# A change to a kernel

A Trainium2 kernel in Tile. Each change is traced through the code before it is run; then its result is given, and at the end why.

## The inputs

From the reference program:

~~~python
kernel_name = 'mk_cond_resid_d2_seqx_r2_b4e9fa'
~~~

The reference program's inputs, by name, type and shape:

~~~text
x: float32 [8, 512, 512]
cond_256: float32 [8, 128]
mask_SxS_bk1: bool [512, 512]
L0_cond_Wq: float32 [512, 512]
L0_cond_Wk: float32 [512, 512]
L0_cond_Wv: float32 [512, 512]
L0_cond_Wo: float32 [512, 512]
L0_cond_rms_scale: float32 [512]
L0_cond_Wc: float32 [1024, 128]
L0_cond_bc: float32 [1024]
L1_cond_q_right: float32 [4, 128]
L1_cond_spectral_gate: float32 [1, 1, 1, 128]
~~~

## The kernel

This version passes the check below.

~~~python
from contextlib import ExitStack
import concourse.bass as bass
import concourse.tile as tile
from concourse import mybir
from concourse._compat import with_exitstack
F32 = mybir.dt.float32
FR = mybir.dt.float32r
I32 = mybir.dt.int32
U8 = mybir.dt.uint8
AF = mybir.ActivationFunctionType
ALU = mybir.AluOpType
AX = mybir.AxisListType
PSUM = bass.MemoryType.PSUM
DRAM = bass.MemoryType.DRAM
B, S, E, P = 8, 512, 512, 128
H, D = 16, 32
NC = E // P
KL = 128
K0 = S - KL
SCALE = D ** -0.5
NEG = -1.0e30
def f32(ap):
    return ap.bitcast(F32)
def small_constants(nc, new, sb, ps, params, wb, mod, nm):
    cond, rms, wc, bc, qr, gate = params
    condT = sb.tile([P, B], F32, name="condT")
    nc.sync.dma_start(condT, cond)
    wcT = new("qh", "wcT", F32, (P, 2 * E))
    nc.sync.dma_start(wcT, wc)
    bcT = sb.tile([P, 8], F32, name="bcT")
    nc.sync.dma_start(bcT, bc)
    rmsT = sb.tile([P, NC], F32, name="rmsT")
    nc.sync.dma_start(rmsT, rms)
    qrT = sb.tile([P, 4], F32, name="qrT")
    nc.sync.dma_start(qrT, qr)
    gateT = sb.tile([P, 1], F32, name="gateT")
    nc.sync.dma_start(gateT, gate)
    sl = sb.tile([P, B], F32, name="sl")
    nc.scalar.activation(sl, condT, AF.Exp, scale=-1.0)
    nc.vector.tensor_scalar_add(sl, sl, 1.0)
    nc.vector.reciprocal(sl, sl)
    nc.vector.tensor_mul(sl, sl, condT)
    pm = ps.tile([P, 8, B], F32, name="pm", tag="pp")
    for j in range(8):
        nc.tensor.matmul(pm[:, j, :], wcT[:, j * P:(j + 1) * P], sl, start=True, stop=True)
    nc.vector.tensor_tensor(mod, pm, bcT.unsqueeze(2).to_broadcast([P, 8, B]), ALU.add)
    nc.vector.tensor_scalar(wb, mod[:, 4:8, :], -1.0, -1.0, ALU.mult, ALU.add)
    nc.vector.tensor_tensor(wb, wb, rmsT.unsqueeze(2).to_broadcast([P, NC, B]), ALU.mult)
    sq = sb.tile([P, B], F32, name="sqq")
    nn = sb.tile([P, 2], F32, name="nn")
    nc.vector.tensor_mul(sq, condT, condT)
    nc.vector.tensor_reduce(nn[:, 0:1], sq, AX.X, ALU.add)
    sq2 = sb.tile([P, 4], F32, name="sq2")
    nc.vector.tensor_mul(sq2, qrT, qrT)
    nc.vector.tensor_reduce(nn[:, 1:2], sq2, AX.X, ALU.add)
    nc.vector.tensor_scalar_add(nn, nn, 1.0e-8)
    rn = sb.tile([P, 2], F32, name="rn")
    tn = sb.tile([P, 2], F32, name="tn")
    nc.scalar.activation(rn, nn, AF.Ln)
    nc.scalar.activation(rn, rn, AF.Exp, scale=-0.5)
    for _ in range(2):
        nc.vector.tensor_mul(tn, rn, rn)
        nc.vector.tensor_mul(tn, tn, nn)
        nc.vector.tensor_scalar(tn, tn, -0.5, 1.5, ALU.mult, ALU.add)
        nc.vector.tensor_mul(rn, rn, tn)
    ql = sb.tile([P, 2, 4], F32, name="ql4")
    qq = sb.tile([P, 2, 4], F32, name="qr4")
    nc.vector.tensor_scalar(ql[:, 0, :], condT[:, 0:4], rn[:, 0:1], None, ALU.mult)
    nc.vector.tensor_scalar(ql[:, 1, :], ql[:, 0, :], -1.0, None, ALU.mult)
    nc.vector.tensor_scalar(qq[:, 0, :], qrT, rn[:, 1:2], None, ALU.mult)
    nc.vector.tensor_scalar(qq[:, 0, :], qq[:, 0, :], gateT, None, ALU.mult)
    nc.vector.tensor_scalar(qq[:, 1, :], qq[:, 0, :], -1.0, None, ALU.mult)
    left = [[(0, 0), (1, 1), (2, 1), (3, 1)], [(1, 0), (0, 0), (3, 1), (2, 0)],
            [(2, 0), (3, 0), (0, 0), (1, 1)], [(3, 0), (2, 1), (1, 0), (0, 0)]]
    right = [[(0, 0), (1, 0), (2, 0), (3, 0)], [(1, 1), (0, 0), (3, 1), (2, 0)],
             [(2, 1), (3, 0), (0, 0), (1, 1)], [(3, 1), (2, 1), (1, 0), (0, 0)]]
    lm = sb.tile([P, 4, 4], F32, name="lm")
    rm = sb.tile([P, 4, 4], F32, name="rm")
    for i in range(4):
        for j in range(4):
            c, s = left[i][j]
            nc.vector.tensor_copy(lm[:, i, j:j + 1], ql[:, s, c:c + 1])
            c, s = right[i][j]
            nc.vector.tensor_copy(rm[:, i, j:j + 1], qq[:, s, c:c + 1])
    tm = sb.tile([P, 4, 4], F32, name="tm")
    for k in range(4):
        dst = nm if k == 0 else tm
        nc.vector.tensor_tensor(dst, lm[:, :, k:k + 1].to_broadcast([P, 4, 4]),
                                rm[:, k:k + 1, :].to_broadcast([P, 4, 4]), ALU.mult)
        if k:
            nc.vector.tensor_add(nm, nm, tm)
    for i in range(4):
        nc.vector.tensor_scalar_add(nm[:, i, i:i + 1], nm[:, i, i:i + 1], 1.0)
@with_exitstack
def tile_kernel(ctx, tc, xT, xk, cond, mask, wq, wk, wv, wo, rms, wc, bc, qr, gate, cst, hot, yT):
    nc = tc.nc
    nc.scalar.preload_act_table_set("natural_log_exp_and_others")
    cs = ctx.enter_context(tc.tile_pool(name="cs", bufs=1))
    fi = cs.tile([1, 1], I32, name="fi")
    consts = cs.tile([P, 2 * P + 1], F32, name="consts")
    nc.sync.dma_start(consts, cst)
    ident, iota = consts[:, 0:P], consts[:, P:2 * P + 1]
    ones = cs.tile([P, P], F32, name="ones")
    nc.vector.memset(ones, 1.0)
    eps = cs.tile([P, 1], F32, name="eps")
    nc.vector.memset(eps, 1.0e-6)
    wb = cs.tile([P, NC, B], F32, name="wb")
    mod = cs.tile([P, 8, B], F32, name="mod")
    nm = cs.tile([P, 4, 4], F32, name="nm")
    shared = (ident, ones, eps, wb, mod, nm)
    params = (cond, rms, wc, bc, qr, gate)
    narrow_path(tc, xT, xk, mask, wq, wk, wv, wo, iota, hot, params, yT, shared, fi)
    wide = nc.values_load(fi[0:1, 0:1], min_val=0, max_val=1 << 26)
    with tc.If(wide > 0):
        wide_path(tc, xT, mask, wq, wk, wv, wo, yT, shared)
def read_mask(nc, new, sb, ps, mask, iota, ident, ones, fi, sel, deadb):
    m0 = new("mt", "m0", U8)
    mc = sb.tile([P, 1], U8, name="mc")
    nc.sync.dma_start(m0[:, K0:S], mask[0:1, K0:S].to_broadcast([P, KL]))
    nc.sync.dma_start(mc, mask[0:1, K0:S].rearrange("o t -> t o"))
    m0f = new("nw2", "m0f")
    nc.vector.tensor_copy(deadb, m0[:, K0:S])
    livec = sb.tile([P, 1], F32, name="livec")
    nc.vector.tensor_copy(livec, mc)
    fl = sb.tile([P, 4], F32, name="fl")
    nc.vector.tensor_reduce(fl[:, 2:3], deadb, AX.X, ALU.min)
    nc.vector.tensor_scalar(deadb, deadb, fl[:, 2:3], None, ALU.subtract)
    nc.vector.tensor_scalar(livec, livec, fl[:, 2:3], -1.0, ALU.subtract, ALU.mult)
    nc.vector.tensor_scalar(livec, livec, 1.0, None, ALU.add)
    lv = new("nw", "lv", F32, (P, KL))
    nc.vector.tensor_scalar(lv, deadb, -1.0, 1.0, ALU.mult, ALU.add)
    nc.vector.tensor_mul(lv, lv, iota[:, 0:P])
    nc.vector.tensor_reduce(fl[:, 3:4], lv, AX.X, ALU.max)
    oh = sb.tile([P, 1], F32, name="oh")
    nc.vector.tensor_mul(oh, livec, iota[:, P:P + 1])
    nc.vector.tensor_tensor(oh, oh, fl[:, 3:4], ALU.is_equal)
    nc.vector.tensor_scalar(sel, ident, livec, None, ALU.mult)
    nc.vector.scalar_tensor_tensor(sel, deadb, oh, sel, ALU.mult, ALU.add)
    def flag():
        mk = new("nw2", "mk", U8, (P, NC, S))
        nc.sync.dma_start(mk, mask.rearrange("(c p) t -> p c t", p=P))
        nc.sync.dma_start(m0[:, 0:K0], mask[0:1, 0:K0].to_broadcast([P, K0]))
        nc.vector.tensor_copy(m0f[:, 0:K0], m0[:, 0:K0])
        nc.vector.tensor_reduce(fl[:, 1:2], m0f[:, 0:K0], AX.X, ALU.add)
        nc.vector.tensor_scalar(fl[:, 2:3], fl[:, 2:3], float(K0), None, ALU.add)
        nc.vector.tensor_tensor(fl[:, 2:3], fl[:, 2:3], fl[:, 1:2], ALU.subtract)
        for c in range(NC):
            df = new("nw", f"df{c}")
            nc.vector.tensor_tensor(df, mk[:, c, :], m0, ALU.not_equal)
            nc.vector.tensor_reduce(fl[:, 0:1], df, AX.X, ALU.add)
            nc.vector.tensor_add(fl[:, 2:3], fl[:, 2:3], fl[:, 0:1])
        pf = ps.tile([1, 1], F32, name="pf", tag="pp")
        nc.tensor.matmul(pf, fl[:, 2:3], ones[:, 0:1], start=True, stop=True)
        nc.vector.tensor_copy(fi, pf)
    return flag
def finish_rstd(nc, ps, ssq, v, r, ones, eps, eng):
    pss = ps.tile([P, S], F32, name="pss", tag="pp")
    nc.tensor.matmul(pss, ones, ssq, start=True, stop=True)
    nc.scalar.activation(v, pss, AF.Identity, bias=eps, scale=1.0 / E)
    nc.scalar.activation(r, v, AF.Ln)
    nc.scalar.activation(r, r, AF.Exp, scale=-0.5)
    eng.tensor_tensor(v, v, r, ALU.mult)
    eng.tensor_tensor(v, v, r, ALU.mult)
    eng.tensor_scalar(v, v, -0.5, 1.5, ALU.mult, ALU.add)
    eng.tensor_tensor(r, r, v, ALU.mult)
def finish_x1(nc, o, r, x, b, c, wb, mod):
    nc.vector.tensor_tensor(o, o, r, ALU.mult)
    nc.scalar.activation(o, o, AF.Identity, bias=mod[:, c, b:b + 1], scale=wb[:, c, b:b + 1])
    nc.gpsimd.tensor_tensor(o, o, x, ALU.add)
def finish_y(nc, y, x1, b, i, nm, yT):
    nc.scalar.activation(y, x1[0], AF.Copy, scale=nm[:, i, 0:1])
    for j in range(1, NC):
        nc.vector.scalar_tensor_tensor(y, x1[j], nm[:, i, j:j + 1], y, ALU.mult, ALU.add)
    nc.sync.dma_start(yT[b, :, i, :], y)
def narrow_path(tc, xT, xk, mask, wq, wk, wv, wo, iota, hot, params, yT, shared, fi):
    nc = tc.nc
    ident, ones, eps, wb, mod, nm = shared
    with ExitStack() as ctx:
        keep = ctx.enter_context(tc.tile_pool(name="keep", bufs=1))
        sb = ctx.enter_context(tc.tile_pool(name="sb", bufs=1))
        dr = ctx.enter_context(tc.tile_pool(name="dr", bufs=1, space=DRAM))
        ps = ctx.enter_context(tc.tile_pool(name="ps", bufs=2, space=PSUM))
        BUFS = {"raw": 2, "a": 12, "wq": 16, "qh": 2, "ql": 1, "xh": 6, "xl": 6, "o": 8, "p": 6, "y": 2,
                "nw": 2, "nw2": 2, "v": 2, "xres": 1, "mt": 1, "mx": 2, "ss": 1, "rstd": 1}
        def new(tag, name, dt=F32, shape=(P, S)):
            return sb.tile(list(shape), dt, name=name, tag=tag, bufs=BUFS[tag])
        qst = [keep.tile([P, 4, 2, S], FR, name=f"qst{i}") for i in range(2)]
        kst = [keep.tile([P, 4, 2, KL], FR, name=f"kst{i}") for i in range(2)]
        kbd = [keep.tile([P, 2, 4, KL], FR, name=f"kbd{i}") for i in range(2)]
        sel = keep.tile([P, P], F32, name="sel")
        deadb = keep.tile([P, KL], F32, name="deadb")
        kd = [dr.tile([B, 2, P, 2, KL], F32, name=f"kd{i}") for i in range(2)]
        vd = dr.tile([B, P, E], F32, name="vd")
        split = {}
        flag = read_mask(nc, new, keep, ps, mask, iota, ident, ones, fi, sel, deadb)
        def load_split(key, w, tag, engs):
            split[key] = ([], [])
            for c in range(NC):
                if c % 2 == 0:
                    raw = new("raw", f"raw_{key}{c}", F32, (P, 2, E))
                    nc.sync.dma_start(raw, w[:, c:c + 2, :])
                h = new(tag, f"{key}h{c}", FR)
                l = new(tag, f"{key}l{c}", FR)
                nc.scalar.copy(h, raw[:, c % 2, :])
                engs[c % len(engs)].tensor_tensor(l, raw[:, c % 2, :], f32(h), ALU.subtract)
                split[key][0].append(h)
                split[key][1].append(l)
        GB = 4
        xr = {}
        xks = {}
        def load_xk(g):
            for i in range(GB):
                xr[g, i] = new("o", f"xr{g}{i}")
                nc.sync.dma_start(xr[g, i], xk[g * GB + i])
        def gather(g):
            for e in range(NC):
                h = new("xh", f"xkh{g}{e}", FR, (P, GB, KL))
                l = new("xl", f"xkl{g}{e}", FR, (P, GB, KL))
                pg = ps.tile([P, GB, KL], F32, name=f"pg{g}{e}", tag="pp")
                for i in range(GB):
                    nc.tensor.matmul(pg[:, i, :], xr[g, i][:, e * P:(e + 1) * P], sel, start=True, stop=True)
                nc.scalar.copy(h, pg)
                nc.vector.tensor_tensor(l, pg, f32(h), ALU.subtract)
                xks[g, e] = (h, l)
        def passes(key, x, e):
            (h, l), (xh, xl) = (split[key][0][e], split[key][1][e]), x
            return (h, xh), (l, xh), (h, xl)
        def key_chunk(g, c):
            if True:
                pk = ps.tile([P, GB, KL], F32, name=f"pk{g}{c}", tag="pm" if c % 2 else "ps")
                for e in range(NC):
                    for n, (w, x) in enumerate(passes("k", xks[g, e], e)):
                        nc.tensor.matmul(pk, w[:, c * P:(c + 1) * P], x,
                                         start=(e == 0 and n == 0), stop=(e == NC - 1 and n == 2))
                kh = new("p", f"kh{g}{c}", FR, (P, GB, KL))
                kl = new("p", f"kl{g}{c}", FR, (P, GB, KL))
                nc.scalar.copy(kh, pk)
                nc.vector.tensor_tensor(kl, pk, f32(kh), ALU.subtract)
                for n, t in enumerate((kh, kl)):
                    nc.sync.dma_start(kd[n][g * GB:(g + 1) * GB, c // 2, :, c % 2, :].rearrange("b p t -> p b t"), f32(t))
        def value_part(g, i):
            if True:
                pv = ps.tile([P, E], F32, name=f"pv{g}{i}", tag="pp")
                for e in range(NC):
                    for n, (w, x) in enumerate(passes("v", xks[g, e], e)):
                        nc.tensor.matmul(pv, x[:, i, :], w,
                                         start=(e == 0 and n == 0), stop=(e == NC - 1 and n == 2))
                vs = new("y", f"vs{g}{i}")
                nc.scalar.copy(vs, pv)
                nc.sync.dma_start(vd[g * GB + i], vs)
        load_xk(0)
        load_split("k", wk, "a", [nc.gpsimd, nc.vector])
        gather(0)
        for c in range(NC):
            key_chunk(0, c)
        load_split("v", wv, "wq", [nc.gpsimd, nc.vector])
        for i in range(GB):
            value_part(0, i)
        load_xk(1)
        hotf = new("qh", "hotf", F32, (8, 8 * KL))
        hotr = new("qh", "hotr", FR, (8, 8 * KL))
        biasr = new("rstd", "biasr", FR, (1, KL))
        nc.sync.dma_start(hotf, hot)
        nc.scalar.copy(hotr, hotf)
        nc.scalar.activation(biasr, deadb[0:1, :], AF.Copy, scale=NEG)
        for i in range(2):
            nc.gpsimd.memset(f32(kbd[i]), 0.0)
            nc.sync.dma_start(f32(qst[i][104:105]).rearrange("p h c (k t) -> p (h c k) t", t=P),
                              ones[0:1, :].unsqueeze(1).to_broadcast([1, 8 * NC, P]))
            nc.sync.dma_start(f32(kst[i][96:104]).rearrange("p h c k -> p (h c k)"), f32(hotr))
            nc.sync.dma_start(f32(kst[i][104:105]).rearrange("p h c k -> p (h c) k"),
                              f32(biasr).unsqueeze(1).to_broadcast([1, 8, KL]))
        gather(1)
        load_split("q", wq, "wq", [nc.gpsimd, nc.vector])
        NS = B * NC
        x_split, q_pair, q_max, p_of, v_of, a_of, o_of, ssum, x_res, rs = {}, {}, {}, {}, {}, {}, {}, {}, {}, {}
        po_of = {}
        def split_x(b, e0):
            raw = new("raw", f"xraw{b}_{e0}", F32, (P, 2, S))
            nc.sync.dma_start(raw, xT[b, :, e0:e0 + 2, :])
            for e in (e0, e0 + 1):
                early = b == 0 and e0
                h = new("a" if early else "xh", f"xh{b}_{e}", FR)
                l = new("a" if early else "xl", f"xl{b}_{e}", FR)
                nc.scalar.copy(h, raw[:, e - e0, :])
                nc.gpsimd.tensor_tensor(l, raw[:, e - e0, :], f32(h), ALU.subtract)
                x_split[b, e] = (h, l)
        def load_keys(p):
            b, i = p // 2, p % 2
            for n, src in enumerate((0, 0, 1)):
                nc.sync.dma_start(f32(kst[i][32 * n:32 * n + 32]).rearrange("d h c t -> d h (c t)"),
                                  kd[src][b, i].rearrange("(h d) c t -> d h (c t)", d=D))
        def load_diagonals(p):
            b, i = p // 2, p % 2
            for h in range(4):
                nc.sync.dma_start(f32(kbd[i][32 * h:32 * h + 32, :, h, :]), kd[0][b, i, 32 * h:32 * h + 32])
        def load_values(b):
            v_of[b] = new("v", f"v{b}")
            nc.sync.dma_start(v_of[b], vd[b])
        def q_ops(g):
            b, c = divmod(g, NC)
            p, cc = divmod(g, 2)
            if cc == 0:
                q_pair[p] = (new("qh", f"qh{p}", FR, (P, 2, S)), new("ql", f"ql{p}", FR, (P, 2, S)))
            pq = ps.tile([P, S], F32, name=f"pq{g}", tag="pp")
            def mm(e, n):
                w, x = passes("q", x_split[b, e], e)[n]
                nc.tensor.matmul(pq, w[:, c * P:(c + 1) * P], x,
                                 start=(e == 0 and n == 0), stop=(e == NC - 1 and n == 2))
            def end():
                qh, ql = q_pair[p]
                nc.scalar.copy(qh[:, cc, :], pq)
                nc.vector.tensor_tensor(ql[:, cc, :], pq, f32(qh[:, cc, :]), ALU.subtract)
            return [lambda e=e, n=n: mm(e, n) for e in range(NC) for n in range(3)] + [end]
        def stack_q(p):
            qh, ql = q_pair[p]
            for n, t in enumerate((qh, ql, qh)):
                for h in range(4):
                    nc.sync.dma_start(f32(qst[p % 2][32 * n:32 * n + 32, h, :, :]), f32(t[32 * h:32 * h + 32, :, :]))
        def max_ops(g):
            p, cc = divmod(g, 2)
            if cc == 0:
                q_max[p] = new("mx", f"mx{p}", F32, (P, NC, 4, 2))
            mx = q_max[p]
            def one(sc):
                pm = ps.tile([P, 4, KL], F32, name=f"pm{g}_{sc}", tag="pm")
                nc.tensor.matmul(pm, q_pair[p][0][:, cc, sc * P:(sc + 1) * P], kbd[p % 2][:, cc, :, :],
                                 start=True, stop=True)
                nc.vector.tensor_reduce(mx[:, sc, :, cc], pm, AX.X, ALU.max)
            return [lambda sc=sc: one(sc) for sc in range(NC)]
        def stack_max(p):
            mx = q_max[p]
            pt = ps.tile([8, S], F32, name=f"pt{p}", tag="pm")
            for sc in range(NC):
                nc.tensor.transpose(pt[:, sc * P:(sc + 1) * P], mx[:, sc].rearrange("p h c -> p (h c)"), ident)
            mt = new("mt", f"mt{p}", FR, (8, S))
            nc.scalar.copy(mt, pt)
            nc.sync.dma_start(f32(qst[p % 2][96:104]).rearrange("p h c s -> p (h c) s"),
                              f32(mt).unsqueeze(1).to_broadcast([8, 8, S]))
        def st_ops(g):
            p, cc = divmod(g, 2)
            p_of[g] = []
            def one(h):
                pst = ps.tile([P, S], F32, name=f"pst{g}_{h}", tag="ps")
                nc.tensor.matmul(pst, kst[p % 2][0:105, h, cc, :], qst[p % 2][0:105, h, cc, :],
                                 start=True, stop=True)
                pr = new("p", f"p{g}_{h}")
                nc.scalar.activation(pr, pst, AF.Exp, scale=SCALE)
                p_of[g].append(pr)
            return [lambda h=h: one(h) for h in range(4)]
        def av(g):
            b, c = divmod(g, NC)
            pav = ps.tile([P, S], F32, name=f"pav{g}", tag="pav", bufs=1)
            psm = ps.tile([P, S], F32, name=f"psm{g}", tag="psm", bufs=1)
            for h in (3, 2, 1, 0):
                nc.tensor.matmul(psm[32 * h:32 * h + 32, :], ones[:, 0:32], p_of[g][h], start=True, stop=True,
                                 tile_position=(0, 32 * h))
            for h in (3, 2, 1, 0):
                nc.tensor.matmul(pav[32 * h:32 * h + 32, :], v_of[b][:, c * P + 32 * h:c * P + 32 * h + 32],
                                 p_of[g][h], start=True, stop=True, tile_position=(0, 32 * h))
            r = new("nw", f"r{g}")
            t = new("nw2", f"t{g}")
            nc.scalar.activation(r, psm, AF.Ln)
            nc.scalar.activation(r, r, AF.Exp, scale=-1.0)
            nc.vector.tensor_tensor(t, psm, r, ALU.mult)
            nc.vector.scalar_tensor_tensor(r, t, 2.0, r, ALU.subtract, ALU.mult)
            nc.vector.tensor_tensor(t, pav, r, ALU.mult)
            ah = new("a", f"ah{g}", FR)
            al = new("a", f"al{g}", FR)
            nc.gpsimd.tensor_scalar(ah, t, 1.0, 0.0, ALU.mult, ALU.add)
            nc.gpsimd.tensor_tensor(al, t, f32(ah), ALU.subtract)
            a_of[g] = (ah, al)
        def wo_mm(b, oc, e, n):
            if (b, oc) not in po_of:
                tag = "pp" if b < B - 1 or oc > 1 else "pm"
                po_of[b, oc] = ps.tile([P, S], F32, name=f"po{b}_{oc}", tag=tag)
            w, a = passes("o", a_of[b * NC + e], e)[n]
            nc.tensor.matmul(po_of[b, oc], w[:, oc * P:(oc + 1) * P], a,
                             start=(e == 0 and n == 0), stop=(e == NC - 1 and n == 2))
        def wo_end(b, oc):
            po = po_of[b, oc]
            o = o_of[b, oc] = new("o", f"o{b}_{oc}")
            nc.scalar.copy(o, po)
            if oc == 0:
                ssum[b] = new("ss", f"ss{b}")
                nc.scalar.activation(ssum[b], po, AF.Square)
            else:
                q = new("nw", f"sq{b}_{oc}")
                nc.scalar.activation(q, po, AF.Square)
                nc.gpsimd.tensor_tensor(ssum[b], ssum[b], q, ALU.add)
        def wo_ops(b, oc):
            return ([lambda e=e, n=n: wo_mm(b, oc, e, n) for e in range(NC) for n in range(3)]
                    + [lambda: wo_end(b, oc)])
        def rstd_of(b):
            rs[b] = new("rstd", f"rstd{b}")
            finish_rstd(nc, ps, ssum[b], new("nw", f"v{b}"), rs[b], ones, eps,
                        nc.gpsimd if b < B - 1 else nc.vector)
        def load_res(b, c):
            t = new("xres", f"xres{b}_{c}", F32, (P, 2, S))
            nc.sync.dma_start(t, xT[b, :, c:c + 2, :])
            x_res[b, c], x_res[b, c + 1] = t[:, 0, :], t[:, 1, :]
        def x1(b, c):
            finish_x1(nc, o_of[b, c], rs[b], x_res[b, c], b, c, wb, mod)
        def y_out(b, i):
            finish_y(nc, new("y", f"y{b}_{i}"), [o_of[b, c] for c in range(NC)], b, i, nm, yT)
        def spread(streams):
            at = []
            for k, (ops, lo, hi) in enumerate(streams):
                for n, op in enumerate(ops):
                    at.append((lo + (hi - lo) * (n + 0.5) / len(ops), k, n, op))
            for _, _, _, op in sorted(at, key=lambda t: t[:3]):
                op()
        def at_batch(g, lag):
            b, i = divmod(g - lag, NC)
            return (b, i) if 0 <= b < B else (None, i)
        split_x(0, 0)
        split_x(0, 2)
        for g in range(-4, NS + 12):
            st = []
            pr, odd = divmod(g, 2)
            if g < 0:
                st.append(([lambda: key_chunk(1, g + 4)], 0.0, 0.3))
                st.append(([lambda: value_part(1, g + 4)], 0.3, 1.0))
            if g == -1:
                st.append(([flag, lambda: small_constants(nc, new, keep, ps, params, wb, mod, nm)], 0.9, 1.0))
            if g == 0:
                st.append(([lambda: load_split("o", wo, "wq", [nc.gpsimd, nc.vector])], 0.0, 0.2))
            if 0 <= g - 1 < NS:
                st.append(([lambda: av(g - 1)], 0.0, 0.1))
            if not odd and 0 <= pr + 2 < NS // 2:
                st.append(([lambda: load_diagonals(pr + 2)], 0.0, 0.05))
            if not odd and 0 <= pr + 1 < NS // 2:
                st.append(([lambda: load_keys(pr + 1)], 0.0, 0.05))
            if odd and 0 <= pr + 1 < NS // 2:
                st.append(([lambda: stack_max(pr + 1)], 0.0, 0.1))
            if 0 <= g + 4 < NS:
                st.append((q_ops(g + 4), 0.05, 0.6))
            b, i = at_batch(g, -5)
            if b is not None and i == 0 and b > 0:
                st.append(([lambda e=e: split_x(b, e) for e in (0, 2)], 0.0, 0.7))
            b2, i = at_batch(g, -1)
            if b2 is not None and i == 0:
                st.append(([lambda: load_values(b2)], 0.5, 0.6))
            if odd and 0 <= pr + 2 < NS // 2:
                st.append(([lambda: stack_q(pr + 2)], 1.0, 1.0))
            if 0 <= g < NS:
                st.append((st_ops(g), 0.05, 0.95))
            if 0 <= g + 3 < NS:
                st.append((max_ops(g + 3), 0.1, 1.0))
            b3, i3 = at_batch(g, 5)
            if b3 is not None:
                st.append((wo_ops(b3, i3), 0.4, 1.0))
            b4, i4 = at_batch(g, 9)
            if b4 is not None:
                ops = {0: [lambda: load_res(b4, 0), lambda: rstd_of(b4), lambda: x1(b4, 0), lambda: x1(b4, 1),
                           lambda: load_res(b4, 2)],
                       1: [lambda: x1(b4, 2), lambda: x1(b4, 3), lambda: y_out(b4, 0)],
                       2: [lambda: y_out(b4, 1), lambda: y_out(b4, 2)],
                       3: [lambda: y_out(b4, 3)]}[i4]
                st.append((ops, 0.0, 0.9))
            spread(st)
def wide_path(tc, xT, mask, wq, wk, wv, wo, yT, shared):
    nc = tc.nc
    ident, ones, eps, wb, mod, nm = shared
    with ExitStack() as ctx:
        sb = ctx.enter_context(tc.tile_pool(name="wsb", bufs=1))
        ps = ctx.enter_context(tc.tile_pool(name="wps", bufs=2, space=PSUM))
        w = {}
        for key, src in (("q", wq), ("k", wk), ("v", wv), ("o", wo)):
            w[key] = sb.tile([P, NC, E], F32, name=f"w_{key}")
            nc.sync.dma_start(w[key], src)
        mk = sb.tile([P, NC, S], U8, name="wmk")
        nc.sync.dma_start(mk, mask.rearrange("(c p) t -> p c t", p=P))
        mb = sb.tile([P, NC, S], F32, name="wmb")
        nc.vector.tensor_copy(mb, mk)
        nc.vector.tensor_scalar(mb, mb, NEG, None, ALU.mult)
        for b in range(B):
            x = sb.tile([P, NC, S], F32, name=f"wx{b}", tag="wx")
            nc.sync.dma_start(x, xT[b])
            qk = {}
            for key in ("q", "k"):
                t = qk[key] = sb.tile([P, NC, S], F32, name=f"w{key}T{b}", tag=f"w{key}T")
                for c in range(NC):
                    pp = ps.tile([P, S], F32, name=f"wp{key}{b}{c}", tag="pp")
                    for e in range(NC):
                        nc.tensor.matmul(pp, w[key][:, e, c * P:(c + 1) * P], x[:, e, :],
                                         start=(e == 0), stop=(e == NC - 1))
                    nc.scalar.copy(t[:, c, :], pp)
            v = sb.tile([P, NC, E], F32, name=f"wv{b}", tag="wvv")
            for c in range(NC):
                pp = ps.tile([P, E], F32, name=f"wpv{b}{c}", tag="pp")
                for e in range(NC):
                    nc.tensor.matmul(pp, x[:, e, c * P:(c + 1) * P], w["v"][:, e, :],
                                     start=(e == 0), stop=(e == NC - 1))
                nc.scalar.copy(v[:, c, :], pp)
            a = sb.tile([P, NC, S], F32, name=f"wa{b}", tag="wa")
            for h in range(H):
                c, r0 = h // 4, 32 * (h % 4)
                pt = sb.tile([P, NC, S], F32, name=f"wpt{b}{h}", tag="wpt", bufs=2)
                for sc in range(NC):
                    pss = ps.tile([P, S], F32, name=f"wps{b}{h}{sc}", tag="pm")
                    nc.tensor.matmul(pss, qk["q"][r0:r0 + 32, c, sc * P:(sc + 1) * P], qk["k"][r0:r0 + 32, c, :],
                                     start=True, stop=True, tile_position=(r0, 0))
                    s = sb.tile([P, S], F32, name=f"ws{b}{h}{sc}", tag="ws", bufs=2)
                    nc.vector.scalar_tensor_tensor(s, pss, SCALE, mb[:, sc, :], ALU.mult, ALU.add)
                    st = sb.tile([P, 3], F32, name=f"wst{b}{h}{sc}", tag="wst", bufs=2)
                    nc.vector.tensor_reduce(st[:, 0:1], s, AX.X, ALU.max)
                    nc.vector.tensor_scalar(st[:, 1:2], st[:, 0:1], 0.1 * NEG, -1.0, ALU.max, ALU.mult)
                    nc.scalar.activation(s, s, AF.Exp, bias=st[:, 1:2])
                    nc.vector.tensor_reduce(st[:, 2:3], s, AX.X, ALU.add)
                    nc.vector.reciprocal(st[:, 2:3], st[:, 2:3])
                    nc.vector.tensor_scalar(s, s, st[:, 2:3], -1.0, ALU.mult, ALU.mult)
                    ptr = ps.tile([P, NC, P], F32, name=f"wptr{b}{h}{sc}", tag="ps")
                    for kc in range(NC):
                        nc.tensor.transpose(ptr[:, kc, :], s[:, kc * P:(kc + 1) * P], ident)
                    nc.scalar.copy(pt[:, :, sc * P:(sc + 1) * P], ptr)
                pav = ps.tile([32, S], F32, name=f"wpav{b}{h}", tag="pav", bufs=1)
                for kc in range(NC):
                    nc.tensor.matmul(pav, v[:, kc, 32 * h:32 * h + 32], pt[:, kc, :],
                                     start=(kc == 0), stop=(kc == NC - 1))
                ah = sb.tile([32, S], F32, name=f"wah{b}{h}", tag="wah", bufs=2)
                nc.scalar.copy(ah, pav)
                nc.sync.dma_start(a[r0:r0 + 32, c, :], ah)
            ss = sb.tile([P, S], F32, name=f"wss{b}", tag="wss")
            os = []
            for oc in range(NC):
                pp = ps.tile([P, S], F32, name=f"wpo{b}{oc}", tag="pp")
                for e in range(NC):
                    nc.tensor.matmul(pp, w["o"][:, e, oc * P:(oc + 1) * P], a[:, e, :],
                                     start=(e == 0), stop=(e == NC - 1))
                o = sb.tile([P, S], F32, name=f"wo{b}{oc}", tag="wo", bufs=4)
                nc.scalar.copy(o, pp)
                os.append(o)
                if oc == 0:
                    nc.scalar.activation(ss, o, AF.Square)
                else:
                    q = sb.tile([P, S], F32, name=f"wsq{b}{oc}", tag="wsq")
                    nc.scalar.activation(q, o, AF.Square)
                    nc.vector.tensor_add(ss, ss, q)
            v = sb.tile([P, S], F32, name=f"wms{b}", tag="wsq")
            r = sb.tile([P, S], F32, name=f"wr{b}", tag="wr")
            finish_rstd(nc, ps, ss, v, r, ones, eps, nc.vector)
            for c in range(NC):
                finish_x1(nc, os[c], r, x[:, c, :], b, c, wb, mod)
            for i in range(NC):
                finish_y(nc, sb.tile([P, S], F32, name=f"wy{b}{i}", tag="wy", bufs=2), os, b, i, nm, yT)
def kernel(x, cond_256, mask_SxS_bk1, L0_cond_Wq, L0_cond_Wk, L0_cond_Wv, L0_cond_Wo, L0_cond_rms_scale,
           L0_cond_Wc, L0_cond_bc, L1_cond_q_right, L1_cond_spectral_gate):
    import numpy as np
    import concourse.bacc as bacc
    from concourse.bass_utils import run_bass_kernel_spmd
    def lay(w):
        return np.asarray(w).T.reshape(NC, P, E).transpose(1, 0, 2)
    x = np.asarray(x)
    cst = np.zeros((P, 2 * P + 1), np.float32)
    cst[:, 0:P] = np.eye(P)
    cst[:, P:2 * P] = np.arange(1, P + 1)
    cst[:, 2 * P] = np.arange(1, P + 1)
    hot = np.zeros((8, 8, KL), np.float32)
    hot[np.arange(8), np.arange(8)] = -1.0
    host = {
        "xT": x.transpose(0, 2, 1).reshape(B, NC, P, S).transpose(0, 2, 1, 3),
        "xk": x[:, K0:, :],
        "cond": np.asarray(cond_256).T,
        "mask": np.asarray(mask_SxS_bk1),
        "wq": lay(L0_cond_Wq),
        "wk": lay(L0_cond_Wk),
        "wv": lay(L0_cond_Wv),
        "wo": lay(L0_cond_Wo),
        "rms": np.asarray(L0_cond_rms_scale).reshape(NC, P).T,
        "wc": np.asarray(L0_cond_Wc).T,
        "bc": np.asarray(L0_cond_bc).reshape(8, P).T,
        "qr": np.asarray(L1_cond_q_right).T,
        "gate": np.asarray(L1_cond_spectral_gate).reshape(1, P).T,
        "cst": cst,
        "hot": hot.reshape(8, 8 * KL),
    }
    nc = bacc.Bacc("TRN2", target_bir_lowering=False, num_devices=1)
    arrays, args = {}, []
    for name, a in host.items():
        a = np.ascontiguousarray(a)
        arrays[f"in_{name}"] = a
        args.append(nc.dram_tensor(f"in_{name}", a.shape, mybir.dt.from_np(a.dtype), kind="ExternalInput").ap())
    args.append(nc.dram_tensor("out_y", (B, P, NC, S), F32, kind="ExternalOutput").ap())
    with tile.TileContext(nc, schedule_with_timeline_sim=True) as tc:
        tile_kernel(tc, *args)
    r = run_bass_kernel_spmd(nc, [arrays], core_ids=[0])
    y = np.asarray(r.results[0]["out_y"])
    return y.transpose(0, 3, 2, 1).reshape(B, S, E)
~~~

## The check

Each version is built for the chip and then run in the instruction-level simulator with its race detector on. The run must end, and the outputs must be finite and agree with the reference within bounds. A version can fail by a data race, a semaphore race, a deadlock, NaN or inf, wrong values, a read of memory that it has not written, or a refusal by the build. The simulator fills memory that was never written with NaN and refuses most reads of bytes that still belong to an earlier tile. Tile gives a tile its slot at its first write; tiles of one tag take their slots in the order in which the code first writes them, while other ready work may be reordered; a deadlock over slots is found when the kernel is built.

## Change 1, to the kernel above

~~~diff
--- before.py
+++ after.py
@@ -192,6 +192,7 @@
         kd = [dr.tile([B, 2, P, 2, KL], F32, name=f"kd{i}") for i in range(2)]
         vd = dr.tile([B, P, E], F32, name="vd")
         split = {}
+        ctx.enter_context(tc.manual_schedule(engines={mybir.EngineType.PE}))
         flag = read_mask(nc, new, keep, ps, mask, iota, ident, ones, fi, sel, deadb)
         def load_split(key, w, tag, engs):
             split[key] = ([], [])
@@ -210,12 +211,17 @@
         xks = {}
         def load_xk(g):
             for i in range(GB):
-                xr[g, i] = new("o", f"xr{g}{i}")
+                if g == 0:
+                    xr[g, i] = new("o", f"xr{g}{i}")
+                else:
+                    if i % 2 == 0:
+                        t = new("qh", f"xr{g}{i}", F32, (P, 2, E))
+                    xr[g, i] = t[:, i % 2, :]
                 nc.sync.dma_start(xr[g, i], xk[g * GB + i])
         def gather(g):
             for e in range(NC):
-                h = new("xh", f"xkh{g}{e}", FR, (P, GB, KL))
-                l = new("xl", f"xkl{g}{e}", FR, (P, GB, KL))
+                h = new("o" if g else "xh", f"xkh{g}{e}", FR, (P, GB, KL))
+                l = new("o" if g else "xl", f"xkl{g}{e}", FR, (P, GB, KL))
                 pg = ps.tile([P, GB, KL], F32, name=f"pg{g}{e}", tag="pp")
                 for i in range(GB):
                     nc.tensor.matmul(pg[:, i, :], xr[g, i][:, e * P:(e + 1) * P], sel, start=True, stop=True)
@@ -251,27 +257,10 @@
         load_xk(0)
         load_split("k", wk, "a", [nc.gpsimd, nc.vector])
         gather(0)
+        load_xk(1)
+        load_split("q", wq, "wq", [nc.gpsimd, nc.vector])
         for c in range(NC):
             key_chunk(0, c)
-        load_split("v", wv, "wq", [nc.gpsimd, nc.vector])
-        for i in range(GB):
-            value_part(0, i)
-        load_xk(1)
-        hotf = new("qh", "hotf", F32, (8, 8 * KL))
-        hotr = new("qh", "hotr", FR, (8, 8 * KL))
-        biasr = new("rstd", "biasr", FR, (1, KL))
-        nc.sync.dma_start(hotf, hot)
-        nc.scalar.copy(hotr, hotf)
-        nc.scalar.activation(biasr, deadb[0:1, :], AF.Copy, scale=NEG)
-        for i in range(2):
-            nc.gpsimd.memset(f32(kbd[i]), 0.0)
-            nc.sync.dma_start(f32(qst[i][104:105]).rearrange("p h c (k t) -> p (h c k) t", t=P),
-                              ones[0:1, :].unsqueeze(1).to_broadcast([1, 8 * NC, P]))
-            nc.sync.dma_start(f32(kst[i][96:104]).rearrange("p h c k -> p (h c k)"), f32(hotr))
-            nc.sync.dma_start(f32(kst[i][104:105]).rearrange("p h c k -> p (h c) k"),
-                              f32(biasr).unsqueeze(1).to_broadcast([1, 8, KL]))
-        gather(1)
-        load_split("q", wq, "wq", [nc.gpsimd, nc.vector])
         NS = B * NC
         x_split, q_pair, q_max, p_of, v_of, a_of, o_of, ssum, x_res, rs = {}, {}, {}, {}, {}, {}, {}, {}, {}, {}
         po_of = {}
@@ -279,9 +268,8 @@
             raw = new("raw", f"xraw{b}_{e0}", F32, (P, 2, S))
             nc.sync.dma_start(raw, xT[b, :, e0:e0 + 2, :])
             for e in (e0, e0 + 1):
-                early = b == 0 and e0
-                h = new("a" if early else "xh", f"xh{b}_{e}", FR)
-                l = new("a" if early else "xl", f"xl{b}_{e}", FR)
+                h = new("xh", f"xh{b}_{e}", FR)
+                l = new("xl", f"xl{b}_{e}", FR)
                 nc.scalar.copy(h, raw[:, e - e0, :])
                 nc.gpsimd.tensor_tensor(l, raw[:, e - e0, :], f32(h), ALU.subtract)
                 x_split[b, e] = (h, l)
@@ -413,52 +401,110 @@
         def at_batch(g, lag):
             b, i = divmod(g - lag, NC)
             return (b, i) if 0 <= b < B else (None, i)
-        split_x(0, 0)
-        split_x(0, 2)
-        for g in range(-4, NS + 12):
+        def last_rows():
+            hotf = new("ql", "hotf", F32, (8, 8 * KL))
+            hotr = new("xres", "hotr", FR, (8, 8 * KL))
+            biasr = new("rstd", "biasr", FR, (1, KL))
+            nc.sync.dma_start(hotf, hot)
+            nc.scalar.copy(hotr, hotf)
+            nc.scalar.activation(biasr, deadb[0:1, :], AF.Copy, scale=NEG)
+            for i in range(2):
+                nc.gpsimd.memset(f32(kbd[i]), 0.0)
+                nc.sync.dma_start(f32(qst[i][104:105]).rearrange("p h c (k t) -> p (h c k) t", t=P),
+                                  ones[0:1, :].unsqueeze(1).to_broadcast([1, 8 * NC, P]))
+                nc.sync.dma_start(f32(kst[i][96:104]).rearrange("p h c k -> p (h c k)"), f32(hotr))
+                nc.sync.dma_start(f32(kst[i][104:105]).rearrange("p h c k -> p (h c) k"),
+                                  f32(biasr).unsqueeze(1).to_broadcast([1, 8, KL]))
+        def last_batch():
+            b = B - 1
+            xs = []
+            for c in (0, 2):
+                load_res(b, c)
+            for oc in range(NC):
+                for n in range(3):
+                    wo_mm(b, oc, NC - 1, n)
+            pss = ps.tile([P, S], F32, name=f"pss{b}", tag="ps")
+            for oc in range(NC):
+                po = po_of[b, oc]
+                q = new("nw" if oc % 2 else "nw2", f"sq{b}_{oc}")
+                nc.scalar.activation(q, po, AF.Square)
+                nc.tensor.matmul(pss, ones, q, start=(oc == 0), stop=(oc == NC - 1))
+                o_of[b, oc] = new("xh", f"o{b}_{oc}")
+                nc.vector.tensor_copy(o_of[b, oc], po)
+            v, r = new("nw", f"v{b}"), new("rstd", f"rstd{b}")
+            nc.scalar.activation(v, pss, AF.Identity, bias=eps, scale=1.0 / E)
+            nc.scalar.activation(r, v, AF.Ln)
+            nc.scalar.activation(r, r, AF.Exp, scale=-0.5)
+            nc.vector.tensor_tensor(v, v, r, ALU.mult)
+            nc.vector.scalar_tensor_tensor(v, v, -0.5, r, ALU.mult, ALU.mult)
+            nc.vector.scalar_tensor_tensor(r, v, 1.5, r, ALU.add, ALU.mult)
+            rs[b] = r
+            for c in range(NC):
+                x1(b, c)
+            for i in range(NC):
+                y_out(b, i)
+        for g in range(-3, NS + 1):
             st = []
             pr, odd = divmod(g, 2)
-            if g < 0:
-                st.append(([lambda: key_chunk(1, g + 4)], 0.0, 0.3))
-                st.append(([lambda: value_part(1, g + 4)], 0.3, 1.0))
-            if g == -1:
-                st.append(([flag, lambda: small_constants(nc, new, keep, ps, params, wb, mod, nm)], 0.9, 1.0))
+            if g == -3:
+                split_x(0, 0)
+                split_x(0, 2)
+                load_split("v", wv, "wq", [nc.gpsimd, nc.vector])
+                last_rows()
+            if -3 <= g < 0:
+                st.append(([lambda i=i: value_part(0, i) for i in ((0, 1), (2,), (3,))[g + 3]], 0.2, 0.8))
+                st.append(([(lambda: gather(1)) if g == -3 else (lambda: None)]
+                           + [lambda c=c: key_chunk(1, c) for c in ((0,), (1,), (2, 3))[g + 3]], 0.2, 1.0))
+            if 0 <= g < 4:
+                st.append(([lambda: value_part(1, g)], 0.4, 1.0))
             if g == 0:
+                st.append(([lambda: small_constants(nc, new, keep, ps, params, wb, mod, nm)], 0.9, 1.0))
+            if g == 2:
+                st.append(([flag], 0.9, 1.0))
+            if g == 4:
                 st.append(([lambda: load_split("o", wo, "wq", [nc.gpsimd, nc.vector])], 0.0, 0.2))
             if 0 <= g - 1 < NS:
                 st.append(([lambda: av(g - 1)], 0.0, 0.1))
-            if not odd and 0 <= pr + 2 < NS // 2:
+            if odd and 0 <= pr + 2 < NS // 2:
                 st.append(([lambda: load_diagonals(pr + 2)], 0.0, 0.05))
             if not odd and 0 <= pr + 1 < NS // 2:
                 st.append(([lambda: load_keys(pr + 1)], 0.0, 0.05))
+                st.append(([lambda: stack_q(pr + 1)], 1.0, 1.0))
             if odd and 0 <= pr + 1 < NS // 2:
-                st.append(([lambda: stack_max(pr + 1)], 0.0, 0.1))
-            if 0 <= g + 4 < NS:
-                st.append((q_ops(g + 4), 0.05, 0.6))
-            b, i = at_batch(g, -5)
-            if b is not None and i == 0 and b > 0:
+                st.append(([lambda: stack_max(pr + 1)], 1.1, 1.1))
+            if 0 <= g + 3 < NS:
+                st.append((q_ops(g + 3), 0.05, 0.6))
+            b, i = divmod(g + 4, NC)
+            if 0 < b < B and i == 0:
                 st.append(([lambda e=e: split_x(b, e) for e in (0, 2)], 0.0, 0.7))
-            b2, i = at_batch(g, -1)
-            if b2 is not None and i == 0:
-                st.append(([lambda: load_values(b2)], 0.5, 0.6))
-            if odd and 0 <= pr + 2 < NS // 2:
-                st.append(([lambda: stack_q(pr + 2)], 1.0, 1.0))
+            bv, i = divmod(g + 1, NC)
+            if bv < B and g >= -1 and i == 0:
+                st.append(([lambda: load_values(bv)], 0.5, 0.6))
             if 0 <= g < NS:
-                st.append((st_ops(g), 0.05, 0.95))
-            if 0 <= g + 3 < NS:
-                st.append((max_ops(g + 3), 0.1, 1.0))
-            b3, i3 = at_batch(g, 5)
-            if b3 is not None:
-                st.append((wo_ops(b3, i3), 0.4, 1.0))
-            b4, i4 = at_batch(g, 9)
-            if b4 is not None:
-                ops = {0: [lambda: load_res(b4, 0), lambda: rstd_of(b4), lambda: x1(b4, 0), lambda: x1(b4, 1),
-                           lambda: load_res(b4, 2)],
-                       1: [lambda: x1(b4, 2), lambda: x1(b4, 3), lambda: y_out(b4, 0)],
-                       2: [lambda: y_out(b4, 1), lambda: y_out(b4, 2)],
-                       3: [lambda: y_out(b4, 3)]}[i4]
-                st.append((ops, 0.0, 0.9))
+                st.append((st_ops(g), 0.15, 0.95))
+            if 0 <= g + 2 < NS:
+                st.append((max_ops(g + 2), 0.1, 1.0))
+            bw, i = divmod(g - 5, NC)
+            if bw >= 0 and g < 29:
+                st.append((wo_ops(bw, i), 0.4, 1.0))
+            if g in (29, 30):
+                for oc in ((0, 1), (2, 3))[g - 29]:
+                    st.append((wo_ops(B - 2, oc), 0.1, 0.9))
+            if g in (31, 32):
+                st.append(([lambda oc=oc, e=e, n=n: wo_mm(B - 1, oc, e, n) for e in range(g - 29)
+                            for oc in ((0, 1), (2, 3))[g - 31] for n in range(3)], 0.2, 1.0))
+                if g == 32:
+                    st.append(([lambda oc=oc, n=n: wo_mm(B - 1, oc, 2, n) for oc in (0, 1) for n in range(3)], 0.2, 1.0))
+            bf, i = divmod(g - 9, NC)
+            fin = [lambda b: load_res(b, 0), rstd_of, lambda b: x1(b, 0), lambda b: x1(b, 1), lambda b: load_res(b, 2),
+                   lambda b: x1(b, 2), lambda b: x1(b, 3), lambda b: y_out(b, 0), lambda b: y_out(b, 1),
+                   lambda b: y_out(b, 2), lambda b: y_out(b, 3)]
+            if bf >= 0 and g < 29:
+                st.append(([lambda f=f: f(bf) for f in (fin[0:5], fin[5:8], fin[8:10], fin[10:])[i]], 0.0, 0.9))
+            if 29 <= g < 33:
+                st.append(([lambda f=f: f(B - 3 + (g - 29) // 2) for f in (fin[0:7], fin[7:])[(g - 29) % 2]], 0.0, 0.9))
             spread(st)
+        last_batch()
 def wide_path(tc, xT, mask, wq, wk, wv, wo, yT, shared):
     nc = tc.nc
     ident, ones, eps, wb, mod, nm = shared
~~~

### Trace

1. The diff, hunk by hunk.
- `tc.manual_schedule(engines={mybir.EngineType.PE})` is entered before `read_mask`.
- `load_xk(1)` moves from four "o" tiles to two "qh" tiles of (P, 2, E).
- `gather(1)` puts its h and l in "o" instead of "xh" and "xl". `gather(0)` keeps "xh" and "xl".
- The prologue now reads: gather(0), load_xk(1), split of wq, key_chunk(0, c). The value work, the constant rows and gather(1) leave it.
- `split_x` loses `early`; all of x goes to "xh" and "xl".
- `last_rows` places hotf in "ql", hotr in "xres", biasr in "rstd".
- `last_batch` is new and uses "xh", "nw", "nw2", "rstd", "xres", "y" and PSUM tag "ps".
- The g loop runs -3 to 32. The q lag is 3, the max lag 2, and the start and end have new streams.
- BUFS and the PSUM tags are unchanged.

2. Renamed tiles and shapes. hotf is 1024 fp32 per partition, 4 KiB, as is ql's 2 × 512. hotr matches xres in the same way. `t[:, i % 2, :]` is (P, E), which is the shape of `xk[g * GB + i]`, and gather reads columns `e * P:(e + 1) * P` of it. The DMA writes each half before gather(1) reads it. In SBUF no tag gains a buffer or a larger tile. This closes.

3. PSUM. "pp", "pm" and "ps" have 2 each, "pav" and "psm" 1 each: 8 tiles. The Trainium skill's PSUM page gives 8 banks per partition, so the count fits exactly. `last_batch` adds only a "ps" tile after the last st_ops at g = 31. This closes on space; order is taken up below.

4. The "o" tag, 8 slots. xr00..xr03 take four. gather(1) at g = -3 writes eight more: four go to free slots and four to those of xr0, released by gather(0), which is earlier. Their last reader is value_part(1, 3) at g = 3. The first o0_0 comes in `wo_end(0, 0)` at g = 5. This closes.

5. The "a" tag, 12 slots. The k split takes 8, last read by key_chunk(1, 3) at g = -1. av(0) at g = 1 needs two. av(6) at g = 7 is the thirteenth and fourteenth a-tile of av; it waits for a_of[0], last read by wo_ops(0, 3) at g = 8. Does the PE need ah6 before that? Only wo of batch 1, from g = 9, reads it. psm6 and pav6 are emptied by ScalarE and VectorE without ah6. This closes.

6. The "xh" tag, 6 slots. Order of first writes: xkh00, xkh01, xkh02, xkh03 from gather(0) take slots 1 to 4. At g = -3 `split_x(0, 0)` writes xh0_0 and xh0_1 into slots 5 and 6. `split_x(0, 2)` then writes xh0_2 and xh0_3, the seventh and eighth tiles. The old code sent these two to "a" through `early`; now they need a released xkh0e. "xl" counts the same way.

7. When is any xkh0e released? `passes("v", xks[g, e], e)` runs over all e inside each `value_part(0, i)`, so all four tiles are read by every value_part. The schedule is `((0, 1), (2,), (3,))[g + 3]`: parts 0 and 1 at g = -3, part 2 at g = -2, part 3 at g = -1. No xkh0e is free before value_part(0, 3) at g = -1.

8. Who needs xh0_2 before that? `if 0 <= g + 3 < NS: st.append((q_ops(g + 3), 0.05, 0.6))` holds at g = -3, so q_ops(0) is issued there. Its 13 ops lie from 0.05 to 0.6: the first at 0.071, the e = 2 matmuls (ops 6 to 8) at about 0.32 to 0.41. value_part(0, 0) is at 0.35 and value_part(0, 1) at 0.65. With the PE kept in the written order, matmul e = 2 of pq0 waits for xh0_2; xh0_2 waits for value_part(0, 3); value_part(0, 3) stands two trips later on the PE. That is a cycle.

9. Does the cycle depend on what manual_schedule does, its body not being printed? Suppose the PE may be reordered. Then the slots of "pp" decide, 2 of them, first written in code order. pq0 at g = -3 (0.071) takes one and holds it until `end()` has read a pq that needs e = 3. The other one serves pv00, the four pg of gather(1) and pv01 in turn.
At g = -2 q_ops(1) starts at 0.071, so pq1 is first written before pv02, which is the single op of value_part at 0.5. pq1 takes the second slot, and its e = 2 matmul also needs xh0_2. Now pv02 needs a "pp" slot, held by pq0 and pq1; both need xh0_2; xh0_2 needs value_part(0, 3), whose pv03 follows pv02. The cycle closes again.

10. Could pq0 end without xh0_2? `return [... for e in range(NC) for n in range(3)] + [end]` requires all four e with stop at e = 3. Could a slot come from xh0_0? It is read by q_ops(0) to q_ops(3), so it is released later still. Neither way out exists.

11. The tail, briefly. wo of batch 7 at g = 31 reads a_of[28] and a_of[29], made at g = 29 and 30. At g = 32 it reads up to a_of[30], and `last_batch` reads a_of[31] after av(31). Each po gets start at e = 0 and stop at e = 3. po7_0 and po7_1 sit in "pm" after the last stack_max at g = 29; po7_2 and po7_3 sit in "pp" after rstd_of(6). Nothing fails here.

12. Weighing. Shapes, space and the tail hold. The start does not: eight x tiles compete for six "xh" slots, and the matmuls that need the last two precede the matmuls that would free them. This holds with the written PE order and, through "pp", with any reordering that keeps the first-write order. The forecast is a slot deadlock, found when the kernel is built, before any value is computed.

Verdict before the run: it deadlocks (chance of passing: 4 in 100).

### Result

The version deadlocked.

~~~text
DeadlockException: Deadlock detected!
Tile xres0_2_1748 (needed by I-1749, InstDMACopy from kernel.py::388) is waiting for a slot of tag 'xres' of pool 'sb' (bufs=1); all of that tag's slots are held by xres0_0_1685.
Tile xh0_2_293 (needed by I-295, InstTensorCopy from kernel.py::273) is waiting for a slot of tag 'xh' of pool 'sb' (bufs=6); all of that tag's slots are held by xh0_0_283, xh0_1_287, xkh00_143, xkh01_152, xkh02_161, xkh03_170.
Tile xraw1_2_658 (needed by I-659, InstDMACopy from kernel.py::269) is waiting for a slot of tag 'raw' of pool 'sb' (bufs=2); all of that tag's slots are held by xraw0_2_291, xraw1_0_626.
If the tiles on a line above must be live at the same time, raise bufs= for their tag or give some of them another tag.
  line 631, in kernel: with tile.TileContext(nc, schedule_with_timeline_sim=True) as tc:
~~~

## Trying a fix

Steps 6 to 9 found it: `xh0_2_293` waits while `xh` holds 6. Restore `early`: `a` has 12, the k split 8. Similar circular waits: `mt0` needs `m0`, held until `flag`, whose `mk` follows `t0`; at g = 29 both `po6` tiles starve `pss5` of `pp`.

~~~diff
--- before.py
+++ after.py
@@ -269,6 +269,7 @@
             nc.sync.dma_start(raw, xT[b, :, e0:e0 + 2, :])
             for e in (e0, e0 + 1):
-                h = new("xh", f"xh{b}_{e}", FR)
-                l = new("xl", f"xl{b}_{e}", FR)
+                early = b == 0 and e0
+                h = new("a" if early else "xh", f"xh{b}_{e}", FR)
+                l = new("a" if early else "xl", f"xl{b}_{e}", FR)
                 nc.scalar.copy(h, raw[:, e - e0, :])
                 nc.gpsimd.tensor_tensor(l, raw[:, e - e0, :], f32(h), ALU.subtract)
@@ -460,5 +461,5 @@
             if g == 0:
                 st.append(([lambda: small_constants(nc, new, keep, ps, params, wb, mod, nm)], 0.9, 1.0))
-            if g == 2:
+            if g == 0:
                 st.append(([flag], 0.9, 1.0))
             if g == 4:
@@ -490,5 +491,5 @@
             if g in (29, 30):
                 for oc in ((0, 1), (2, 3))[g - 29]:
-                    st.append((wo_ops(B - 2, oc), 0.1, 0.9))
+                    st.append((wo_ops(B - 2, oc), 0.2, 0.9))
             if g in (31, 32):
                 st.append(([lambda oc=oc, e=e, n=n: wo_mm(B - 1, oc, e, n) for e in range(g - 29)
~~~

Four early tiles and eight k tiles fill `a` exactly; the k tiles end at g = -1, before av(0). `flag` at g = 0 takes `nw2` and `nw` before av(0) and frees `m0` by VectorE work alone. `pss5` at 0.193 now precedes `po6_0` at about 0.227. No space is added. The remaining risk is another wait in the rewritten PE order that the first deadlock hid, so passing is likely but not sure. Chance of passing: 80 in 100.

The patched version passed the check.

The run confirms that the `xh` deadlock is gone; the patched version was not run on a chip. The `early` lines cure it. No run tested the `flag` or `wo_ops` hunk alone, and the `po6` wait assumes that `manual_schedule`, whose body is not printed, keeps the written PE order. "by VectorE work alone" is false: `flag` also loads `mk` and `m0` by DMA. Given up: the placing of all of x in "xh" and "xl", the later `flag` and the earlier `wo_ops`. Placing `pss5` in "ps" might serve instead of the last hunk.

## Why change 1 failed

The rule that decides the case is Tile's: a slot frees only after its tile's last use, here a read, and a tile of the tag that finds no free slot waits for that. Here the last reader stood behind work that needed the waiting tile.

Before the change, the `early` lines kept the second half of batch 0's x out of "xh" and "xl", so its place never depended on the value work.

Tile also keeps the first writes of one tag in program order. A tile can therefore wait behind an earlier tile of its tag that is not ready, even while a slot stands free.

On a chip. The build stops while the instructions are being ordered, so no program exists and nothing reaches a chip.

The trace in hindsight. The forecast was right. Steps 6 to 8 decided it, and step 9's doubt about PE order does not matter to the xh cycle.

Step 11 is false where it says "Nothing fails here". At g = 29 po6_0 and po6_1 both start at about 0.13 and take both "pp" slots, and pss5 follows at about 0.19, ahead of their remaining matmuls. That is a cycle if the PE keeps the written order. Step 12's "the tail hold" falls with it. The patched version starts those streams after pss5.

The trace also missed `flag` at g = 2. m0 holds the one "mt" slot that mt0 needs at g = -1, while flag's "nw" and "nw2" tiles follow r0 and t0, which need mt0. The patched version moves it to g = 0. Neither of these two faults was shown by a run alone.

To carry over. When work is reordered or tiles change tags, count for each tag the tiles live at each first write. Where none of the slots is free, find whether the release that the new tile waits for stands behind an instruction that needs a tile still waiting. Repeat it for PSUM tags where two accumulations are interleaved and a third tile of that tag is first written between their matmuls.
